# Reordering and pacing of the filler work that is interleaved with the attention units

A Trainium2 kernel in Tile, reviewed for correctness before it was run.

## The reference

~~~python
import numpy as np
import jax
import jax.numpy as jnp
def _softmax(x, axis=-1):
    return jax.nn.softmax(x, axis=axis)
def _gelu(x):
    return jax.nn.gelu(x, approximate=True)
def _silu(x):
    return jax.nn.silu(x)
def _sigmoid(x):
    return jax.nn.sigmoid(x)
def _layernorm(x, axis=-1, eps=1e-5):
    m = jnp.mean(x, axis=axis, keepdims=True)
    v = jnp.var(x, axis=axis, keepdims=True)
    return (x - m) / jnp.sqrt(v + eps)
def _scatter_add(tgt, idx, src, axis=0):
    return tgt.at[idx].add(src)
def _segment_sum(src, seg, n):
    return jax.ops.segment_sum(src, seg, n)
kernel_name = 'mk_conv_preact_d2_conv_nchw512_8a238e'
def setup_inputs(seed: int = 0):
    np.random.seed(seed)
    _w = jnp.asarray
    def _rec_inputs():
        import jax
        import jax.numpy as jnp
        _gk = jax.random.key(seed)
        x = -0.0002928 + 1 * jax.random.normal(jax.random.fold_in(_gk, 1), (8, 512, 32, 32), jnp.float32)
        return x
    x = _rec_inputs()
    def _L0_conv_setup():
        import jax, jax.numpy as jnp
        import numpy as np
        B, C1, C2, N, F, HEADS, E = (8, 512, 512, 2, 32, 4, 0.5)
        C = int(C2 * E)
        HD = C // HEADS
        BN_EPS = 0.001
        def conv2d(x, w, pad):
            return jax.lax.conv_general_dilated(x, w, (1, 1), [(pad, pad), (pad, pad)], dimension_numbers=('NCHW', 'OIHW', 'NCHW'))
        def bn_eval(x, p):
            g, b, m, v = p
            s = (g / jnp.sqrt(v + BN_EPS))[:, None, None]
            return (x - m[:, None, None]) * s + b[:, None, None]
        def cbs(x, w, p, pad):
            return jax.nn.silu(bn_eval(conv2d(x, w, pad), p))
        def bot_attention(x, qkv_w, rw, rh):
            b, c, h, w = x.shape
            hw = h * w
            qkv = conv2d(x, qkv_w, 0).reshape(b, 3, HEADS, HD, hw)
            q, k, v = (qkv[:, 0], qkv[:, 1], qkv[:, 2])
            r = (rw + rh).reshape(1, HEADS, HD, hw)
            logits = jnp.einsum('bhdi,bhdj->bhij', q, k + r) * HD ** (-0.5)
            a = jax.nn.softmax(logits, axis=-1)
            out = jnp.einsum('bhij,bhdj->bhdi', a, v)
            return out.reshape(b, c, h, w)
        key = jax.random.key(seed)
        ks = iter(jax.random.split(key, 32))
        def nrm(shape, s=0.05):
            return jax.random.normal(next(ks), shape, jnp.float32) * s
        def bnp(cc):
            return jnp.stack([1.0 + 0.1 * jax.random.normal(next(ks), (cc,), jnp.float32), 0.1 * jax.random.normal(next(ks), (cc,), jnp.float32), 0.1 * jax.random.normal(next(ks), (cc,), jnp.float32), 0.5 + jax.random.uniform(next(ks), (cc,), jnp.float32)])
        return {'x': jax.random.normal(next(ks), (B, C1, F, F), jnp.float32), 'cv1_w': nrm((2 * C, C1, 1, 1)), 'cv1_bn': bnp(2 * C), 'cv2_w': nrm((C2, (2 + N) * C, 1, 1)), 'cv2_bn': bnp(C2), 'm_cv1_w': nrm((N, C, C, 3, 3)), 'm_cv1_bn': jnp.stack([bnp(C) for _ in range(N)]), 'm_qkv_w': nrm((N, 3 * C, C, 1, 1)), 'm_rw': jax.random.normal(next(ks), (N, 1, HEADS, HD, 1, F), jnp.float32), 'm_rh': jax.random.normal(next(ks), (N, 1, HEADS, HD, F, 1), jnp.float32), 'm_cv2_w': nrm((N, C, C, 1, 1)), 'm_cv2_bn': jnp.stack([bnp(C) for _ in range(N)])}
    _L0_conv_all = _L0_conv_setup()
    _L0_conv_in = {k: v for k, v in _L0_conv_all.items() if k in ('cv1_w', 'cv1_bn', 'cv2_w', 'cv2_bn', 'm_cv1_w', 'm_cv1_bn', 'm_qkv_w', 'm_rw', 'm_rh', 'm_cv2_w', 'm_cv2_bn', )}
    del _L0_conv_all
    def _L1_conv_setup():
        import jax, jax.numpy as jnp
        import numpy as np
        B, C_IN, H, W_ = (16, 512, 96, 96)
        C_OUT, K, G = (512, 1, 16)
        STRIDE, PAD, DIL = (1, 0, 1)
        key = jax.random.key(seed)
        k1, k2, k3, k4 = jax.random.split(key, 4)
        x = jax.random.normal(k1, (B, C_IN, H, W_), dtype=jnp.float32)
        conv = jax.random.normal(k2, (C_OUT, C_IN, K, K), dtype=jnp.float32)
        S = jax.random.normal(k3, (C_IN, G), dtype=jnp.float32)
        T = jax.random.normal(k4, (C_OUT, G), dtype=jnp.float32)
        return {'x': x, 'conv': conv, 'S': S, 'T': T}
    _L1_conv_all = _L1_conv_setup()
    _L1_conv_in = {k: v for k, v in _L1_conv_all.items() if k in ('conv', 'S', 'T', )}
    del _L1_conv_all
    return {
        "x": x,
        "L0_conv_cv1_w": _L0_conv_in["cv1_w"],
        "L0_conv_cv1_bn": _L0_conv_in["cv1_bn"],
        "L0_conv_cv2_w": _L0_conv_in["cv2_w"],
        "L0_conv_cv2_bn": _L0_conv_in["cv2_bn"],
        "L0_conv_m_cv1_w": _L0_conv_in["m_cv1_w"],
        "L0_conv_m_cv1_bn": _L0_conv_in["m_cv1_bn"],
        "L0_conv_m_qkv_w": _L0_conv_in["m_qkv_w"],
        "L0_conv_m_rw": _L0_conv_in["m_rw"],
        "L0_conv_m_rh": _L0_conv_in["m_rh"],
        "L0_conv_m_cv2_w": _L0_conv_in["m_cv2_w"],
        "L0_conv_m_cv2_bn": _L0_conv_in["m_cv2_bn"],
        "L1_conv_conv": _L1_conv_in["conv"],
        "L1_conv_S": _L1_conv_in["S"],
        "L1_conv_T": _L1_conv_in["T"],
    }
def reference(x, L0_conv_cv1_w, L0_conv_cv1_bn, L0_conv_cv2_w, L0_conv_cv2_bn, L0_conv_m_cv1_w, L0_conv_m_cv1_bn, L0_conv_m_qkv_w, L0_conv_m_rw, L0_conv_m_rh, L0_conv_m_cv2_w, L0_conv_m_cv2_bn, L1_conv_conv, L1_conv_S, L1_conv_T):
    import jax
    import jax.numpy as jnp
    def _L0_conv_ref(x, cv1_w, cv1_bn, cv2_w, cv2_bn, m_cv1_w, m_cv1_bn, m_qkv_w, m_rw, m_rh, m_cv2_w, m_cv2_bn):
        import jax, jax.numpy as jnp
        import numpy as np
        B, C1, C2, N, F, HEADS, E = (8, 512, 512, 2, 32, 4, 0.5)
        C = int(C2 * E)
        HD = C // HEADS
        BN_EPS = 0.001
        def conv2d(x, w, pad):
            return jax.lax.conv_general_dilated(x, w, (1, 1), [(pad, pad), (pad, pad)], dimension_numbers=('NCHW', 'OIHW', 'NCHW'))
        def bn_eval(x, p):
            g, b, m, v = p
            s = (g / jnp.sqrt(v + BN_EPS))[:, None, None]
            return (x - m[:, None, None]) * s + b[:, None, None]
        def cbs(x, w, p, pad):
            return jax.nn.silu(bn_eval(conv2d(x, w, pad), p))
        def bot_attention(x, qkv_w, rw, rh):
            b, c, h, w = x.shape
            hw = h * w
            qkv = conv2d(x, qkv_w, 0).reshape(b, 3, HEADS, HD, hw)
            q, k, v = (qkv[:, 0], qkv[:, 1], qkv[:, 2])
            r = (rw + rh).reshape(1, HEADS, HD, hw)
            logits = jnp.einsum('bhdi,bhdj->bhij', q, k + r) * HD ** (-0.5)
            a = jax.nn.softmax(logits, axis=-1)
            out = jnp.einsum('bhij,bhdj->bhdi', a, v)
            return out.reshape(b, c, h, w)
        t = cbs(x, cv1_w, cv1_bn, 0)
        ys = [t[:, :C], t[:, C:]]
        for i in range(N):
            yi = ys[-1]
            z = cbs(yi, m_cv1_w[i], m_cv1_bn[i], 1)
            z = bot_attention(z, m_qkv_w[i], m_rw[i], m_rh[i])
            z = jax.nn.silu(bn_eval(conv2d(z, m_cv2_w[i], 0), m_cv2_bn[i]))
            ys.append(yi + z)
        return cbs(jnp.concatenate(ys, axis=1), cv2_w, cv2_bn, 0)
    def _L1_conv_ref(x, conv, S, T):
        import jax, jax.numpy as jnp
        import numpy as np
        B, C_IN, H, W_ = (16, 512, 96, 96)
        C_OUT, K, G = (512, 1, 16)
        STRIDE, PAD, DIL = (1, 0, 1)
        s_hat = jax.nn.softmax(S, axis=1)
        t_hat = jax.nn.softmax(T, axis=1)
        s = jnp.argmax(s_hat, axis=1)
        t = jnp.argmax(t_hat, axis=1)
        c_in = S.shape[0]
        c_out = T.shape[0]
        s_gain = s_hat[jnp.arange(c_in), s]
        t_gain = t_hat[jnp.arange(c_out), t]
        x_scaled = x * s_gain[None, :, None, None]
        mask = (t[:, None] == s[None, :]).astype(conv.dtype)
        w_eff = conv * t_gain[:, None, None, None] * mask[:, :, None, None]
        dense = jax.lax.conv_general_dilated(x_scaled, w_eff, window_strides=(STRIDE, STRIDE), padding=((PAD, PAD), (PAD, PAD)), rhs_dilation=(DIL, DIL), dimension_numbers=('NCHW', 'OIHW', 'NCHW'))
        p = jnp.argsort(t, stable=True)
        return dense[:, p[p]]
    def _gn(v, G=32, eps=1e-5):
        B_, C_, H_, W_ = v.shape
        g = v.reshape(B_, G, C_ // G, H_, W_)
        m = jnp.mean(g, axis=(2, 3, 4), keepdims=True)
        s = jnp.var(g, axis=(2, 3, 4), keepdims=True)
        return ((g - m) / jnp.sqrt(s + eps)).reshape(v.shape)
    def _ln_c(v, eps=1e-6):
        m = jnp.mean(v, axis=1, keepdims=True)
        s = jnp.var(v, axis=1, keepdims=True)
        return (v - m) / jnp.sqrt(s + eps)
    def _ln_t(v, eps=1e-5):
        m = jnp.mean(v, axis=-1, keepdims=True)
        s = jnp.var(v, axis=-1, keepdims=True)
        return (v - m) / jnp.sqrt(s + eps)
    def _to_tokens(v):
        B_, C_, H_, W_ = v.shape
        return v.reshape(B_, C_, H_ * W_).transpose(0, 2, 1)
    def _from_tokens(t, like):
        B_, C_, H_, W_ = like.shape
        return t.transpose(0, 2, 1).reshape(B_, C_, H_, W_)
    x = x + _L0_conv_ref(_gn(x), L0_conv_cv1_w, L0_conv_cv1_bn, L0_conv_cv2_w, L0_conv_cv2_bn, L0_conv_m_cv1_w, L0_conv_m_cv1_bn, L0_conv_m_qkv_w, L0_conv_m_rw, L0_conv_m_rh, L0_conv_m_cv2_w, L0_conv_m_cv2_bn)
    x = x + _L1_conv_ref(_gn(x), L1_conv_conv, L1_conv_S, L1_conv_T)
    return x
_drawn_inputs = setup_inputs
def setup_inputs(seed=0):
    import zlib
    import numpy as np
    out = dict(_drawn_inputs(seed))
    spreads = {}
    factors = {}
    for name, (base, spread) in spreads.items():
        noise = np.random.default_rng([zlib.crc32(name.encode()), seed]).standard_normal(out[name].shape)
        drawn = base * np.exp(spread * noise) if base else spread * noise
        out[name] = jnp.asarray(drawn.astype(out[name].dtype))
    for name, factor in factors.items():
        out[name] = (out[name] * factor).astype(out[name].dtype)
    return out
~~~

## The kernel before

This version deadlocked:

~~~text
DeadlockException: Deadlock detected!
Tile xr_0_0_0_3658 (needed by I-3659, InstDMACopy from kernel.py::57) is waiting for a slot of tag 'gr' of pool 'gr' (bufs=2); all of that tag's slots are held by res_0_1_0_3587, res_0_1_1_3620.
Tile w_cv2_0_0_2_3747 (needed by I-3748, InstDMACopy from kernel.py::57) is waiting for a slot of tag 'w' of pool 'wp' (bufs=4); all of that tag's slots are held by w_cv2_0_0_0_3660, w_cv2_0_0_1_3694, w_m2_0_1_3585, w_qkv_2_0_3440.
Tile q_2_0_3436 (needed by I-3472, InstActivation from kernel.py::247) is waiting for a slot of tag 'q' of pool 'qkvp' (bufs=2); all of that tag's slots are held by q_0_1_2049, q_1_1_2737.
Tile qk_2_0_1_0_1_3570 (needed by I-3571, InstMatmult from kernel.py::125) is waiting for a slot of tag 'bank' of pool 'ps_f' (bufs=3); all of that tag's slots are held by qk_2_0_0_0_0_3469, qk_2_0_0_0_1_3473, qk_2_0_1_0_0_3555.
Tile k_2_1_5137 (needed by I-5139, InstDMACopy from kernel.py::57) is waiting for a slot of tag 'k' of pool 'qkvp' (bufs=2); all of that tag's slots are held by k_2_0_3437, k_3_0_4310.
If the tiles on a line above must be live at the same time, raise bufs= for their tag or give some of them another tag.
  line 639, in kernel: with tile.TileContext(nc) as tc:
~~~

~~~python
from contextlib import ExitStack
import concourse.bass as bass
import concourse.tile as tile
from concourse import mybir
from concourse.bass import ts
from concourse.masks import make_identity
from concourse._compat import with_exitstack
F32 = mybir.dt.float32
AF = mybir.ActivationFunctionType
ALU = mybir.AluOpType
AX = mybir.AxisListType
PSUM = bass.MemoryType.PSUM
P = 128
NB = 8
CT = 4
IT = 2
F = 32
HW = F * F
HALF = 512
NBLK = 2
HD = 64
NG = 16
KT = 8
NGR = 17
BN_CV1, BN_CV2, BN_M1, BN_M2, BN_ALL = 0, 4, 8, 12, 16
@with_exitstack
def conv_preact_kernel(ctx: ExitStack, tc: tile.TileContext, x, cv1, cv2, mcv1, qkv, mcv2, bn, rw, rh, conv, s_in, t_in, out):
    nc = tc.nc
    stt = nc.vector.scalar_tensor_tensor
    def pool(name, bufs, **kw):
        return ctx.enter_context(tc.tile_pool(name=name, bufs=bufs, **kw))
    const = pool("const", 1)
    dram = pool("dram", 1, space=bass.MemoryType.DRAM)
    small = pool("small", 2)
    qkvp = pool("qkvp", 2)
    stp = pool("stp", 9)
    one = pool("one", 1)
    wp = pool("wp", 4)
    gx = pool("gx", 4)
    gy = pool("gy", 4)
    gr = pool("gr", 2)
    tp = pool("tp", 3)
    wt = pool("wt", 3)
    ps_l = pool("ps_l", 1, space=PSUM)
    ps_m = pool("ps_m", 1, space=PSUM)
    ps_o = pool("ps_o", 1, space=PSUM)
    ps_f = pool("ps_f", 3, space=PSUM)
    def pair(p, tag, name):
        return p.tile([P, 2, HALF], F32, tag=tag, name=name)
    def bank(name):
        return ps_f.tile([P, HALF], F32, tag="bank", name=name)
    def half_tile(name):
        return tp.tile([P, HALF], F32, tag="t", name=name)
    def flat(t):
        return t.rearrange("p a b -> p (a b)")
    def load(dst, src):
        nc.sync.dma_start(out=dst, in_=src)
    def weights(name, shape, src):
        t = wp.tile([P, *shape], F32, tag="w", name=name)
        load(t, src)
        return t
    bn_sb = const.tile([P, 4, BN_ALL], F32, name="bn_sb")
    s_sb = const.tile([P, 2, CT, NG], F32, name="s_sb")
    rw_sb = const.tile([P, NBLK, IT, F], F32, name="rw_sb")
    rh_sb = const.tile([P, NBLK, IT, F], F32, name="rh_sb")
    w_m1 = [[dram.tile([P, IT, IT, 3, P], F32, name=f"w_m1_{i}_{r}") for r in range(6)] for i in range(NBLK)]
    w_l1 = [dram.tile([P, CT, 256], F32, name=f"w_l1_{c}") for c in range(2)]
    r_dram = [dram.tile([P, IT, HW], F32, name=f"r_{i}") for i in range(NBLK)]
    y_dram = [[dram.tile([P, IT, HW], F32, name=f"y_{n}_{j}") for j in range(4)] for n in range(NB)]
    x2_dram = [dram.tile([P, 2, CT, HALF], F32, name=f"x2_{n}") for n in range(NB)]
    ident = const.tile([P, P], F32, name="ident")
    make_identity(nc, ident)
    ones = const.tile([P, P], F32, name="ones")
    nc.gpsimd.memset(ones, 1.0)
    mhalf = const.tile([P, BN_ALL], F32, name="mhalf")
    nc.gpsimd.memset(mhalf, -0.5)
    gmat = const.tile([P, P], F32, name="gmat")
    nc.gpsimd.memset(gmat, 1.0 / 16.0)
    g3 = gmat.rearrange("p (g e) -> p g e", e=16)
    nc.gpsimd.affine_select(out=g3, in_=g3, pattern=[[-16, 8], [0, 16]], compare_op=ALU.is_ge, fill=0.0, base=0, channel_multiplier=1)
    nc.gpsimd.affine_select(out=g3, in_=g3, pattern=[[16, 8], [0, 16]], compare_op=ALU.is_ge, fill=0.0, base=15, channel_multiplier=-1)
    ybuf = const.tile([P, IT, F + 4, F], F32, name="ybuf")
    nc.vector.memset(ybuf, 0.0)
    planes = [const.tile([P, NGR, F + 2], F32, name=f"plane{j}") for j in range(4)]
    for t in planes:
        nc.gpsimd.memset(t, 0.0)
    plane_count = [0]
    def y_rows(c, h):
        return ybuf[:, c, 1 + 16 * h : 17 + 16 * h].rearrange("p r x -> p (r x)")
    bn_s = const.tile([P, BN_ALL], F32, name="bn_s")
    bn_b = const.tile([P, BN_ALL], F32, name="bn_b")
    def bn_silu(dst, src, col):
        nc.scalar.activation(dst, src, AF.Silu, bias=bn_b[:, col : col + 1], scale=bn_s[:, col : col + 1])
    class GroupNorm:
        def __init__(self, name):
            self.name = name
            self.st = small.tile([P, CT, 2, 6], F32, tag="st", bufs=3, name=f"st_{name}")
        def stats(self, k, h, src):
            nc.vector.bn_stats(self.st[:, k, h], src)
        def mean(self):
            self.mv = small.tile([P, CT, 2], F32, tag="mv", name=f"mv_{self.name}")
            for k in range(CT):
                nc.vector.bn_aggr(self.mv[:, k], self.st[:, k].rearrange("p h s -> p (h s)"))
            ps = bank(f"gm_{self.name}")
            nc.tensor.matmul(ps[:, :CT], gmat, self.mv[:, :, 0], start=True, stop=True)
            self.gm = small.tile([P, CT], F32, tag="gm", name=f"gms_{self.name}")
            nc.vector.tensor_copy(self.gm, ps[:, :CT])
            self.d = small.tile([P, CT], F32, tag="gd", name=f"gd_{self.name}")
            nc.vector.tensor_tensor(self.d, self.mv[:, :, 0], self.gm, ALU.subtract)
            nc.vector.tensor_tensor(self.d, self.d, self.d, ALU.mult)
            nc.vector.tensor_tensor(self.d, self.d, self.mv[:, :, 1], ALU.add)
        def var(self):
            ps = bank(f"gv_{self.name}")
            nc.tensor.matmul(ps[:, :CT], gmat, self.d, start=True, stop=True)
            v = small.tile([P, CT], F32, tag="gv", name=f"gvs_{self.name}")
            nc.vector.tensor_scalar_add(v, ps[:, :CT], 1e-5)
            self.rstd = small.tile([P, CT], F32, tag="gr", name=f"gr_{self.name}")
            nc.gpsimd.tensor_tensor(self.rstd, v, mhalf[:, :CT], ALU.pow)
            self.off = small.tile([P, CT], F32, tag="go", name=f"go_{self.name}")
            stt(self.off, self.gm, -1.0, self.rstd, ALU.mult, ALU.mult)
        def apply(self, k, dst, src):
            nc.vector.tensor_scalar(dst, src, self.rstd[:, k : k + 1], self.off[:, k : k + 1], ALU.mult, ALU.add)
    def accumulate(ps, terms):
        for n, (w, moving) in enumerate(terms):
            nc.tensor.matmul(ps, w, moving, start=(n == 0), stop=(n == len(terms) - 1))
            if n % 2 and n < len(terms) - 1:
                yield 1.72
        yield 1.72 if len(terms) % 2 == 0 else 0.86
    class Image:
        def __init__(self, n):
            self.n = n
        def load_x(self):
            n = self.n
            self.gn0 = GroupNorm(f"a{n}")
            self.xs = {}
            for h in range(2):
                for kp in range(2):
                    t = pair(gx, "gx", f"x_{n}_{h}_{kp}")
                    load(t, x[n, kp, :, :, ts(h, HALF)])
                    for k in range(2):
                        self.gn0.stats(2 * kp + k, h, t[:, k])
                    self.xs[h, kp] = t
        def norm_x(self):
            self.gn0.mean()
            self.gn0.var()
            for (h, kp), t in self.xs.items():
                for k in range(2):
                    self.gn0.apply(2 * kp + k, t[:, k], t[:, k])
        def conv1(self, cp):
            n = self.n
            w = weights(f"w_cv1_{n}_{cp}", (CT, 256), cv1[cp])
            for h in range(2):
                for co in range(IT):
                    ps = bank(f"cv1_{n}_{cp}_{co}_{h}")
                    yield from accumulate(ps, [(w[:, k, ts(co, P)], self.xs[h, k // 2][:, k % 2]) for k in range(CT)])
                    dst = half_tile(f"y0_{n}_{co}_{h}") if cp == 0 else y_rows(co, h)
                    bn_silu(dst, ps, BN_CV1 + IT * cp + co)
                    load(y_dram[n][cp][:, co, ts(h, HALF)], dst)
        def conv3(self, i):
            n = self.n
            name = f"{n}_{i}"
            groups = ybuf.rearrange("p c r x -> p (c r x)").rearrange("p (g r x) -> p g r x", r=4, x=F)
            d = [groups[:, 0:NGR, r] for r in range(4)] + [groups[:, 1 : NGR + 1, r] for r in range(2)]
            def temp(nm):
                return wt.tile([P, NGR, F], F32, tag="wt", name=f"{nm}_{name}")
            def plane():
                plane_count[0] += 1
                return planes[plane_count[0] % 4]
            def inner(u):
                return u[:, :, 1 : F + 1]
            def product(r, u):
                w = weights(f"w_m1_{name}_{r}", (IT, IT, 3, P), w_m1[i][r])
                ps = bank(f"m1_{name}_{r}")
                terms = [(c, dx) for c in range(IT) for dx in range(3)]
                for co in range(IT):
                    for j, (c, dx) in enumerate(terms):
                        nc.tensor.matmul(
                            ps[:, ts(co, 256)].rearrange("p (t x) -> p t x", x=F),
                            w[:, co, c, dx],
                            u[:, 9 * c : 9 * c + 8, dx : dx + F],
                            start=(j == 0),
                            stop=(j == len(terms) - 1),
                        )
                        if j % 3 == 2 and (co, j) != (1, 5):
                            yield 1.33
                yield 1.33
                self.ps = ps
            z = self.z = qkvp.tile([P, IT, HW], F32, tag="z", bufs=1, name=f"z_{name}")
            y4 = z.rearrange("p c (t j x) -> p (c t) j x", j=4, x=F)
            y = [y4[:, :, j] for j in range(4)]
            def tx(ap):
                return ap.rearrange("p (g x) -> p g x", x=F)
            mm, ss, dd = (pair(gx, "gx", f"{q}_{name}") for q in ("mm", "ss", "dd"))
            a, b = temp("a"), temp("b")
            stt(a, d[2], -4.0, d[4], ALU.mult, ALU.add)
            stt(b, d[1], -4.0, d[3], ALU.mult, ALU.add)
            u1, u2 = plane(), plane()
            nc.vector.tensor_tensor(inner(u1), a, b, ALU.add)
            nc.vector.tensor_tensor(inner(u2), a, b, ALU.subtract)
            a, b = temp("a2"), temp("b2")
            nc.vector.tensor_tensor(a, d[4], d[2], ALU.subtract)
            nc.vector.tensor_tensor(b, d[3], d[1], ALU.subtract)
            u3, u4 = plane(), plane()
            stt(inner(u3), b, 2.0, a, ALU.mult, ALU.add)
            stt(inner(u4), b, -2.0, a, ALU.mult, ALU.add)
            yield from product(1, u1)
            nc.scalar.copy(mm[:, 0], self.ps)
            yield from product(2, u2)
            u0, u5 = plane(), plane()
            nc.gpsimd.tensor_tensor(inner(u0), d[0], d[2], ALU.subtract)
            nc.gpsimd.tensor_tensor(inner(u5), d[5], d[3], ALU.subtract)
            stt(inner(u0), inner(u0), 4.0, a, ALU.mult, ALU.add)
            stt(inner(u5), b, -4.0, inner(u5), ALU.mult, ALU.add)
            nc.vector.tensor_tensor(ss[:, 0], mm[:, 0], self.ps, ALU.add)
            nc.vector.tensor_tensor(dd[:, 0], mm[:, 0], self.ps, ALU.subtract)
            yield from product(3, u3)
            nc.scalar.copy(mm[:, 1], self.ps)
            yield from product(4, u4)
            nc.vector.tensor_tensor(ss[:, 1], mm[:, 1], self.ps, ALU.add)
            nc.vector.tensor_tensor(dd[:, 1], mm[:, 1], self.ps, ALU.subtract)
            stt(y[1], tx(dd[:, 1]), 2.0, tx(dd[:, 0]), ALU.mult, ALU.add)
            stt(y[2], tx(ss[:, 1]), 4.0, tx(ss[:, 0]), ALU.mult, ALU.add)
            nc.vector.tensor_tensor(ss[:, 0], ss[:, 0], ss[:, 1], ALU.add)
            stt(dd[:, 0], dd[:, 1], 8.0, dd[:, 0], ALU.mult, ALU.add)
            yield from product(0, u0)
            nc.vector.tensor_tensor(y[0], tx(self.ps), tx(ss[:, 0]), ALU.add)
            yield from product(5, u5)
            nc.vector.tensor_tensor(y[3], tx(self.ps), tx(dd[:, 0]), ALU.add)
            for co in range(IT):
                bn_silu(z[:, co], z[:, co], BN_M1 + IT * i + co)
        def project(self, i):
            name = f"{self.n}_{i}"
            z = self.z
            self.q = qkvp.tile([P, IT, HW], F32, tag="q", name=f"q_{name}")
            self.k = qkvp.tile([P, IT, HW], F32, tag="k", name=f"k_{name}")
            self.v = qkvp.tile([P, KT, 256], F32, tag="v", name=f"v_{name}")
            load(self.k, r_dram[i])
            w = weights(f"w_qkv_{name}", (IT, 768), qkv[i])
            for hp in range(IT):
                for sel in (1, 0):
                    for h in range(2):
                        ps = bank(f"qk_{name}_{hp}_{sel}_{h}")
                        yield from accumulate(
                            ps, [(w[:, c, ts(IT * sel + hp, P)], z[:, c, ts(h, HALF)]) for c in range(IT)]
                        )
                        if sel == 0:
                            nc.scalar.mul(self.q[:, hp, ts(h, HALF)], ps, HD**-0.5)
                        else:
                            dst = self.k[:, hp, ts(h, HALF)]
                            nc.vector.tensor_tensor(dst, ps, dst, ALU.add)
                if hp == 0:
                    for j2 in range(KT // 2):
                        ps = bank(f"v_{name}_{j2}")
                        for j in range(2):
                            for c in range(IT):
                                nc.tensor.matmul(
                                    ps[:, ts(j, 256)],
                                    z[:, c, ts(2 * j2 + j, P)],
                                    w[:, c, 512:768],
                                    start=(c == 0),
                                    stop=(c == IT - 1),
                                )
                        yield 1.77
                        nc.scalar.copy(flat(self.v[:, 2 * j2 : 2 * j2 + 2]), ps)
        def conv_m2(self, i):
            n = self.n
            name = f"{n}_{i}"
            w = weights(f"w_m2_{name}", (IT, 256), mcv2[i])
            q = self.q
            for h in range(2):
                res = pair(gr, "gr", f"res_{name}_{h}")
                load(res, y_dram[n][1 + i][:, :, ts(h, HALF)])
                for co in range(IT):
                    ps = bank(f"m2_{name}_{co}_{h}")
                    yield from accumulate(ps, [(w[:, c, ts(co, P)], q[:, c, ts(h, HALF)]) for c in range(IT)])
                    t = half_tile(f"m2s_{name}_{co}_{h}")
                    bn_silu(t, ps, BN_M2 + IT * i + co)
                    dst = y_rows(co, h) if i == 0 else res[:, co]
                    nc.vector.tensor_tensor(dst, res[:, co], t, ALU.add)
                    load(y_dram[n][2 + i][:, co, ts(h, HALF)], dst)
        def conv2(self, h):
            n = self.n
            if h == 0:
                self.gn1 = GroupNorm(f"b{n}")
            ys = []
            for j in range(4):
                t = pair(gy, "gy", f"y_{n}_{h}_{j}")
                load(t, y_dram[n][j][:, :, ts(h, HALF)])
                ys.append(t)
            for cp in range(2):
                res = pair(gr, "gr", f"xr_{n}_{h}_{cp}")
                load(res, x[n, cp, :, :, ts(h, HALF)])
                for c in range(2):
                    co = 2 * cp + c
                    w = weights(f"w_cv2_{n}_{h}_{co}", (2 * CT, P), cv2[co])
                    ps = bank(f"cv2_{n}_{h}_{co}")
                    yield from accumulate(ps, [(w[:, k], ys[k // 2][:, k % 2]) for k in range(2 * CT)])
                    t = half_tile(f"cv2s_{n}_{h}_{co}")
                    bn_silu(t, ps, BN_CV2 + co)
                    nc.vector.tensor_tensor(res[:, c], res[:, c], t, ALU.add)
                    self.gn1.stats(co, h, res[:, c])
                load(x2_dram[n][:, h, 2 * cp : 2 * cp + 2], res)
        def norm_x2(self):
            self.gn1.mean()
            self.gn1.var()
        def last(self, h):
            n = self.n
            x2, xn = [], []
            for kp in range(2):
                t = pair(gy, "gy", f"x2_{n}_{h}_{kp}")
                load(t, x2_dram[n][:, h, 2 * kp : 2 * kp + 2])
                u = pair(gy, "gy", f"xn_{n}_{h}_{kp}")
                for k in range(2):
                    self.gn1.apply(2 * kp + k, u[:, k], t[:, k])
                x2.append(t)
                xn.append(u)
            for cp in range(2):
                w = weights(f"w_l1_{n}_{h}_{cp}", (CT, 256), w_l1[cp])
                for c in range(2):
                    ps = bank(f"l1_{n}_{h}_{2 * cp + c}")
                    yield from accumulate(ps, [(w[:, k, ts(c, P)], xn[k // 2][:, k % 2]) for k in range(CT)])
                    nc.vector.tensor_tensor(x2[cp][:, c], ps, x2[cp][:, c], ALU.add)
                load(out[n, cp, :, :, ts(h, HALF)], x2[cp])
    class Unit:
        def __init__(self, im, i, hp, half):
            self.name = f"{im.n}_{i}_{hp}_{half}"
            self.im, self.hp, self.half = im, hp, half
            self.st, self.mx = [], None
        def begin(self):
            self.q, self.k, self.v = self.im.q, self.im.k, self.im.v
        def logits(self, t):
            if t == 0:
                self.begin()
            lg = pair(ps_l, "lg", f"lg_{self.name}_{t}")
            for h in range(2):
                r = slice(HD * h, HD * h + HD)
                nc.tensor.matmul(
                    lg[:, h], self.k[r, self.hp, ts(t, P)], self.q[r, self.hp, ts(self.half, HALF)], start=True, stop=True
                )
            st = pair(stp, "st", f"st_{self.name}_{t}")
            nc.scalar.copy(flat(st), flat(lg))
            self.st.append(st)
            if t == 1:
                self.mx = pair(one, "mx", f"mx_{self.name}")
                nc.vector.tensor_tensor(flat(self.mx), flat(self.st[0]), flat(lg), ALU.max)
            elif t > 1:
                nc.vector.tensor_tensor(flat(self.mx), flat(self.mx), flat(lg), ALU.max)
        def top(self):
            self.nm = small.tile([P, 2, 4], F32, tag="nm", name=f"nm_{self.name}")
            for h in range(2):
                mt = bank(f"mt_{self.name}_{h}").rearrange("p (c i) -> p c i", i=P)
                for c in range(4):
                    nc.tensor.transpose(mt[:, c], self.mx[:, h, ts(c, P)], ident)
                nc.vector.tensor_reduce(self.nm[:, h], mt, AX.X, ALU.max, negate=True)
        def spread(self):
            self.mb = pair(ps_m, "mb", f"mb_{self.name}")
            for h in range(2):
                for c in range(4):
                    nc.tensor.transpose(self.mb[:, h, ts(c, P)], self.nm[:, h, c : c + 1].to_broadcast([P, P]), ident)
        def soften(self, t):
            st = flat(self.st[t])
            nc.vector.tensor_tensor(st, st, flat(self.mb), ALU.add)
            nc.scalar.activation(st, st, AF.Exp)
            if t == 1:
                self.acc = pair(one, "acc", f"sum_{self.name}")
                nc.gpsimd.tensor_tensor(flat(self.acc), flat(self.st[0]), st, ALU.add)
            elif t > 1:
                nc.gpsimd.tensor_tensor(flat(self.acc), flat(self.acc), st, ALU.add)
        def values(self, t):
            if t == 0:
                self.po = ps_o.tile([P, HALF], F32, tag="po", name=f"po_{self.name}")
            for h in range(2):
                c0 = P * self.hp + HD * h
                nc.tensor.matmul(
                    self.po[HD * h : HD * h + HD],
                    self.v[:, t, c0 : c0 + HD],
                    self.st[t][:, h],
                    start=(t == 0),
                    stop=(t == KT - 1),
                )
        def finish(self):
            den = bank(f"den_{self.name}")
            for h in range(2):
                nc.tensor.matmul(den[HD * h : HD * h + HD], ones[:, :HD], self.acc[:, h], start=True, stop=True)
            rb = small.tile([P, HALF], F32, tag="rb", bufs=1, name=f"rb_{self.name}")
            nc.vector.reciprocal(rb, den)
            nc.vector.tensor_tensor(self.q[:, self.hp, ts(self.half, HALF)], self.po, rb, ALU.mult)
    def small_parameters():
        nc.scalar.dma_start(out=bn_sb, in_=bn)
        nc.scalar.dma_start(out=rw_sb, in_=rw)
        nc.scalar.dma_start(out=rh_sb, in_=rh)
        nc.scalar.dma_start(out=s_sb[:, 0], in_=s_in)
        nc.scalar.dma_start(out=s_sb[:, 1], in_=t_in)
        nc.vector.tensor_scalar_add(bn_b, bn_sb[:, 3], 1e-3)
        nc.gpsimd.tensor_tensor(bn_s, bn_b, mhalf, ALU.pow)
        nc.vector.tensor_tensor(bn_s, bn_s, bn_sb[:, 0], ALU.mult)
        nc.vector.tensor_tensor(bn_b, bn_sb[:, 2], bn_s, ALU.mult)
        nc.vector.tensor_tensor(bn_b, bn_sb[:, 1], bn_b, ALU.subtract)
    def positions(i):
        for hp in range(IT):
            t = pair(stp, "st", f"r_{i}_{hp}")
            nc.gpsimd.tensor_tensor(
                flat(t).rearrange("p (r c) -> p r c", c=F),
                rw_sb[:, i, hp].unsqueeze(1).to_broadcast([P, F, F]),
                rh_sb[:, i, hp].unsqueeze(2).to_broadcast([P, F, F]),
                ALU.add,
            )
            load(r_dram[i][:, hp], flat(t))
    def transform_weights(i):
        for co in range(IT):
            def piece(nm):
                return flat(pair(stp, "st", f"{nm}_{i}_{co}"))[:, : IT * 3 * P]
            w0, w1, w2 = (piece(f"raw{dy}") for dy in range(3))
            for dy, t in enumerate((w0, w1, w2)):
                load(t, mcv1[i, co, dy])
            a, e, g1, c, f, g3 = (piece(nm) for nm in ("ga", "ge", "g1", "gc", "gf", "g3"))
            nc.scalar.mul(a, w1, 1.0 / 6.0)
            nc.gpsimd.tensor_tensor(e, w0, w2, ALU.add)
            stt(g1, e, -1.0 / 6.0, a, ALU.mult, ALU.subtract)
            stt(e, e, -1.0 / 6.0, a, ALU.mult, ALU.add)
            nc.scalar.mul(a, w0, 0.25)
            nc.scalar.mul(c, w1, 1.0 / 12.0)
            stt(f, w0, 0.25, w2, ALU.mult, ALU.add)
            stt(g3, f, 1.0 / 6.0, c, ALU.mult, ALU.add)
            stt(f, f, 1.0 / 6.0, c, ALU.mult, ALU.subtract)
            for r, t in enumerate((a, g1, e, g3, f, w2)):
                load(w_m1[i][r][:, co].rearrange("p c t o -> p (c t o)"), t)
    def last_weights():
        weff = [pair(stp, "st", f"weff_{j}") for j in range(2)]
        for j in range(2):
            load(weff[j], conv[:, 2 * j : 2 * j + 2])
        scr = flat(pair(stp, "st", "scr")).rearrange("p (a k g) -> p a k g", a=8, g=NG)
        gi = scr[:, 0]
        gi_i = scr[:, 7].bitcast(mybir.dt.int32)
        nc.gpsimd.iota(gi_i, pattern=[[0, 2 * CT], [1, NG]], base=-NG, channel_multiplier=0)
        nc.vector.tensor_copy(gi, gi_i)
        full = [P, 2 * CT, NG]
        sc = s_sb.rearrange("p a k g -> p (a k) g")
        cols = small.tile([P, 4, 2 * CT], F32, tag="cols", bufs=1, name="cols")
        top, rsum, gain, idx = (cols[:, j] for j in range(4))
        def wide(v):
            return v.unsqueeze(2).to_broadcast(full)
        e, oh, lower = scr[:, 1], scr[:, 2], scr[:, 3]
        nc.vector.tensor_reduce(top, sc, AX.X, ALU.max)
        nc.vector.tensor_tensor(e, sc, wide(top), ALU.subtract)
        nc.scalar.activation(e, e, AF.Exp)
        nc.vector.tensor_reduce(rsum, e, AX.X, ALU.add)
        nc.vector.reciprocal(rsum, rsum)
        nc.vector.tensor_tensor(e, e, wide(rsum), ALU.mult)
        nc.vector.tensor_reduce(gain, e, AX.X, ALU.max)
        nc.vector.tensor_tensor(oh, e, wide(gain), ALU.is_equal)
        nc.vector.tensor_tensor(oh, oh, gi, ALU.mult)
        nc.vector.tensor_reduce(idx, oh, AX.X, ALU.min)
        nc.vector.tensor_tensor(oh, gi, wide(idx), ALU.is_equal)
        nc.vector.tensor_tensor(lower, gi, wide(idx), ALU.is_gt)
        oht = pair(stp, "st", "oht")[:NG]
        for a in range(2):
            ps = bank(f"oht_{a}")
            for k in range(CT):
                nc.tensor.transpose(ps[:NG, ts(k, P)], oh[:, CT * a + k], ident)
            nc.vector.tensor_copy(oht[:, a], ps[:NG])
        for k in range(CT):
            ps = bank(f"mask_{k}")
            nc.tensor.matmul(ps, oht[:, 1, ts(k, P)], oht[:, 0], start=True, stop=True)
            wk = weff[k // 2][:, k % 2]
            stt(wk, wk, gain[:, CT + k : CT + k + 1], ps, ALU.mult, ALU.mult)
        tri = small.tile([P, P], F32, tag="tri", bufs=1, name="tri")
        nc.gpsimd.affine_select(
            out=tri, in_=ones, pattern=[[1, P]], compare_op=ALU.is_gt, fill=0.0, base=0, channel_multiplier=-1
        )
        rank = small.tile([P, CT], F32, tag="rank", bufs=1, name="rank")
        for k in range(CT):
            ps = bank(f"rank_{k}")
            terms = [(ones, lower[:, CT + c]) for c in range(CT)] + [(ones, oh[:, CT + c]) for c in range(k)]
            terms.append((tri, oh[:, CT + k]))
            for n, (w, rhs) in enumerate(terms):
                nc.tensor.matmul(ps[:, :NG], w, rhs, start=(n == 0), stop=(n == len(terms) - 1))
            nc.vector.tensor_tensor(e[:, k], ps[:, :NG], oh[:, CT + k], ALU.mult)
        nc.vector.tensor_reduce(rank, e[:, :CT], AX.X, ALU.add)
        io = pair(stp, "st", "io")
        io_i = io[:, 1].bitcast(mybir.dt.int32)
        nc.gpsimd.iota(io_i, pattern=[[1, HALF]], base=0, channel_multiplier=0)
        nc.vector.tensor_copy(io[:, 0], io_i)
        perm = [pair(stp, "st", f"perm_{j}") for j in range(2)]
        for k in range(CT):
            nc.vector.tensor_scalar(perm[k // 2][:, k % 2], io[:, 0], rank[:, k : k + 1], None, ALU.is_equal)
        w1 = [pair(stp, "st", f"w1_{j}") for j in range(2)]
        for o in range(CT):
            ps = bank(f"w1_{o}")
            for k in range(CT):
                nc.tensor.matmul(
                    ps, perm[k // 2][:, k % 2, ts(o, P)], weff[k // 2][:, k % 2], start=(k == 0), stop=(k == CT - 1)
                )
            nc.vector.tensor_copy(w1[o // 2][:, o % 2], ps)
        for i in range(CT):
            ps = bank(f"w2_{i}")
            for k in range(CT):
                nc.tensor.matmul(
                    ps, w1[k // 2][:, k % 2, ts(i, P)], perm[k // 2][:, k % 2], start=(k == 0), stop=(k == CT - 1)
                )
            t = half_tile(f"wl_{i}")
            nc.vector.tensor_scalar(t, ps, gain[:, i : i + 1], None, ALU.mult)
            for c in range(2):
                load(w_l1[c][:, i], t[:, ts(c, 256)])
    images = [Image(n) for n in range(NB)]
    slots = []
    for p in range(0, NB, 2):
        slots += [(images[p], 0), (images[p + 1], 0), (images[p], 1), (images[p + 1], 1)]
    units = [Unit(im, i, hp, half) for im, i in slots for hp in range(IT) for half in range(2)]
    def run(g):
        for _ in g:
            pass
    def background(im):
        yield 28.0, im.conv2(0)
        yield 28.0, im.conv2(1)
        def tail(h):
            if h == 0:
                im.norm_x2()
            yield from im.last(h)
        yield 14.0, tail(0)
        yield 14.0, tail(1)
    queue = []
    def call(f, *a):
        f(*a)
        return
        yield
    def slot_filler(s):
        todo = []
        if s + 1 < len(slots):
            im, i = slots[s + 1]
            if i == 0:
                todo += [(0.0, call(im.load_x)), (0.0, call(im.norm_x))]
                todo += [(14.0, im.conv1(1)), (14.0, im.conv1(0))]
            else:
                todo += [(7.0, im.conv_m2(0))]
            todo += [(32.0, im.conv3(i)), (21.0, im.project(i))]
        if s > 0 and slots[s - 1][1] == 1:
            im = slots[s - 1][0]
            todo.append((7.0, im.conv_m2(1)))
            queue.extend(background(im))
        total = sum(c for c, _ in todo)
        target = 116.0 if s < len(slots) - 1 else 1e9
        extra = []
        while queue and total + queue[0][0] <= target + 10.0:
            c, g = queue.pop(0)
            extra.append((c, g))
            total += c
        if s + 1 < len(slots) and slots[s + 1][1] == 1 and extra:
            todo[1:1] = extra[:1]
            todo += extra[1:]
        else:
            todo += extra
        return total, todo
    small_parameters()
    images[0].load_x()
    transform_weights(0)
    images[0].norm_x()
    run(images[0].conv1(1))
    run(images[0].conv1(0))
    positions(0)
    last_weights()
    run(images[0].conv3(0))
    transform_weights(1)
    positions(1)
    run(images[0].project(0))
    for t in range(KT):
        units[0].logits(t)
    for s in range(len(slots)):
        total, todo = slot_filler(s)
        state = {"done": 0.0}
        def filler():
            for _, g in todo:
                for cost in g:
                    state["done"] += cost
                    yield
        fill = filler()
        def advance(share):
            while state["done"] < share * total:
                if next(fill, "end") == "end":
                    break
        steps = 4 * (KT + 2)
        for j in range(4):
            u = units[4 * s + j]
            nxt = units[4 * s + j + 1] if 4 * s + j + 1 < len(units) else None
            base = j * (KT + 2)
            u.top()
            advance((base + 1) / steps)
            u.spread()
            for t in range(KT):
                advance((base + 1.5 + t) / steps)
                u.soften(t)
                u.values(t)
                if nxt:
                    nxt.logits(t)
            u.finish()
            advance((base + KT + 2) / steps)
        for _ in fill:
            pass
    im = images[NB - 1]
    run(im.conv_m2(1))
    for _, g in list(queue) + list(background(im)):
        run(g)
def kernel(**inputs):
    import numpy as np
    import concourse.bacc as bacc
    from concourse.bass_utils import run_bass_kernel_spmd
    a = {k: np.asarray(v) for k, v in inputs.items()}
    def tiled(w):
        w = w.reshape(*w.shape[:-2], -1, P, w.shape[-1])
        return np.swapaxes(w, -3, -2)
    def bn_cols(p):
        return p.reshape(4, -1, P).transpose(2, 0, 1)
    def halves(w):
        return w.reshape(P, -1, 2, 256).transpose(2, 0, 1, 3)
    m1, m2 = a["L0_conv_m_cv1_bn"], a["L0_conv_m_cv2_bn"]
    bns = [a["L0_conv_cv1_bn"], a["L0_conv_cv2_bn"], *m1, *m2]
    taps = a["L0_conv_m_cv1_w"].reshape(NBLK, IT, P, IT, P, 3, 3).transpose(0, 1, 5, 4, 3, 6, 2)
    arrays = {
        "x": a["x"].reshape(NB, 2, 2, P, HW).transpose(0, 1, 3, 2, 4),
        "cv1": halves(tiled(a["L0_conv_cv1_w"][:, :, 0, 0].T)),
        "cv2": a["L0_conv_cv2_w"][:, :, 0, 0].reshape(CT, P, 2 * CT, P).transpose(0, 3, 2, 1),
        "mcv1": taps.reshape(NBLK, IT, 3, P, IT * 3 * P),
        "qkv": tiled(a["L0_conv_m_qkv_w"][:, :, :, 0, 0].transpose(0, 2, 1)),
        "mcv2": tiled(a["L0_conv_m_cv2_w"][:, :, :, 0, 0].transpose(0, 2, 1)),
        "bn": np.concatenate([bn_cols(p) for p in bns], axis=2),
        "rw": a["L0_conv_m_rw"].reshape(NBLK, IT, P, F).transpose(2, 0, 1, 3),
        "rh": a["L0_conv_m_rh"].reshape(NBLK, IT, P, F).transpose(2, 0, 1, 3),
        "conv": tiled(a["L1_conv_conv"][:, :, 0, 0]),
        "s": tiled(a["L1_conv_S"]),
        "t": tiled(a["L1_conv_T"]),
    }
    nc = bacc.Bacc("TRN2", target_bir_lowering=False, num_devices=1)
    given, args = {}, []
    for name, v in arrays.items():
        v = np.ascontiguousarray(v)
        given[f"in_{name}"] = v
        args.append(nc.dram_tensor(f"in_{name}", v.shape, mybir.dt.from_np(v.dtype), kind="ExternalInput").ap())
    args.append(nc.dram_tensor("out_0", (NB, 2, P, 2, HW), F32, kind="ExternalOutput").ap())
    with tile.TileContext(nc) as tc:
        conv_preact_kernel(tc, *args)
    r = run_bass_kernel_spmd(nc, [given], core_ids=[0])
    return r.results[0]["out_0"].transpose(0, 1, 3, 2, 4).reshape(NB, 512, F, F)
~~~

## The change

While the attention units of one slot run, a filler generator traces the convolutions that prepare the next slot. The change places the `conv_m2(1)` of the slot before ahead of `conv3` and `project`, so that its `q` tile is finished with before the new `q` is written. It also computes `needed`, the cost of the work the next slot depends on. `advance` is then driven so that this part is traced by 72% of the slot, before the next slot's first `logits` are emitted.

~~~diff
--- before.py
+++ after.py
@@ -532,13 +532,16 @@
                 todo += [(0.0, call(im.load_x)), (0.0, call(im.norm_x))]
                 todo += [(14.0, im.conv1(1)), (14.0, im.conv1(0))]
             else:
                 todo += [(7.0, im.conv_m2(0))]
-            todo += [(32.0, im.conv3(i)), (21.0, im.project(i))]
         if s > 0 and slots[s - 1][1] == 1:
             im = slots[s - 1][0]
             todo.append((7.0, im.conv_m2(1)))
             queue.extend(background(im))
+        if s + 1 < len(slots):
+            im, i = slots[s + 1]
+            todo += [(32.0, im.conv3(i)), (21.0, im.project(i))]
+        needed = sum(c for c, _ in todo)
         total = sum(c for c, _ in todo)
         target = 116.0 if s < len(slots) - 1 else 1e9
         extra = []
         while queue and total + queue[0][0] <= target + 10.0:
@@ -547,11 +550,12 @@
             total += c
         if s + 1 < len(slots) and slots[s + 1][1] == 1 and extra:
             todo[1:1] = extra[:1]
             todo += extra[1:]
+            needed += extra[0][0]
         else:
             todo += extra
-        return total, todo
+        return needed, total, todo
     small_parameters()
     images[0].load_x()
     transform_weights(0)
     images[0].norm_x()
@@ -565,18 +569,19 @@
     run(images[0].project(0))
     for t in range(KT):
         units[0].logits(t)
     for s in range(len(slots)):
-        total, todo = slot_filler(s)
+        needed, total, todo = slot_filler(s)
         state = {"done": 0.0}
         def filler():
             for _, g in todo:
                 for cost in g:
                     state["done"] += cost
                     yield
         fill = filler()
         def advance(share):
-            while state["done"] < share * total:
+            goal = max(share * total, min(1.0, share / 0.72) * needed + 0.1)
+            while state["done"] < goal:
                 if next(fill, "end") == "end":
                     break
         steps = 4 * (KT + 2)
         for j in range(4):
~~~

## The check

The check is the build for the chip, then a run in the instruction-level simulator with its race detector on. The run must end, and the outputs must be finite and agree with the reference within bounds. The ways it can end:

A. it passes
B. a data race: two accesses to the same memory (SBUF, PSUM or DRAM) that nothing orders, a PSUM bank conflict among them
C. a semaphore race: a wait that different increments can meet, or an increment or clear that is not ordered with a wait and can change what the wait sees
D. deadlock or hang: instructions wait on each other for ever, whether the build finds the cycle, the simulator stops, or the run times out
E. NaN or inf turns up in an output or on the way
F. wrong values: finite, but they differ from the reference by more than the check allows
G. a read of memory that was never written or still holds another tile's data, or an access out of bounds
H. the build refuses the kernel: no space, an operand or instruction that the hardware rules do not allow, or a check of the builder such as low-precision accumulation
I. the chip stops the program with an error

## The review, before the run

**Slots of `q`, `k`, `v` (the reported deadlock).** `q` has two buffers. `q` of slot s-1 is last read by `conv_m2`, and `q` of slot s+1 is first written in `project`; both are in the filler of slot s.
- When s+1 has i=1, slot s-1 is the same image with i=0, and `conv_m2(0)` is first in `todo`.
- When s+1 has i=0 and s ≥ 3, slot s-1 has i=1, and its `conv_m2(1)` is now appended before `project`.
- At most two `q` tiles are therefore live when a third is written.
- `k` of slot s is last read in j=2 and `v` in the last `values` of slot s, so two buffers suffice for each.

The other lines of the old report (`bank`, `gr`, `w`) follow from this one.

**Other tags, live tiles in program order.** If every count fits, program order is itself a valid schedule, because tiles of one tag are first written in order.
- `st` (9): at `nxt.logits(0)` the current unit still holds eight, since `st[0]` is read again in `soften(1)`. The new tile is the ninth. At t=1 six old plus two new remain.
- `bank` (3): one paused filler accumulation plus one of `mt`, `den` or a GroupNorm bank.
- `gx` (4): four `x` tiles until `conv1(0)` ends, then `mm`, `ss`, `dd`.
- `gy` (4): four `ys`, or two `x2` plus two `xn`.
- `gr`, `w`, `t`: one each, because the filler is sequential. `wt`: two of three. `z`: one, dead before the next `conv3`.
- GroupNorm `st` (3): `st_b` spans several slots beside one `st_a`, so two. The `rstd` and `off` tiles of `gn1` live from `tail(0)` to `tail(1)` with no other GroupNorm between.

**Pacing, the least trusted place.** `nxt.logits(0)` in j=3 binds `self.im.q` and reads it, so `project` must be completely traced, including the eviction after its last yield. The goal is already `needed + 0.1` at the end of j=2 (share 30/40 = 0.75 > 0.72).

The sums of actual yields are below the nominal costs:

| Work | Actual | Nominal |
|---|---|---|
| `conv1` | 13.76 | 14 |
| `conv_m2` | 6.88 | 7 |
| `conv3` | 24 × 1.33 = 31.92 | 32 |
| `project` | 13.76 + 7.08 = 20.84 | 21 |
| `conv2` | 27.52 | 28 |
| tail | 13.76 | 14 |

Finishing the needed part leaves `done` short of the goal. The loop must then resume past the last eviction, into an extra or to "end". In slot 0, 80.28 < 81.1; in slot 6, 87.16 < 88.1. The inserted `extra[:1]` precedes `conv3` and is counted by `needed += extra[0][0]`. In the last slot `needed` is 7.

**Shared buffers.** `ybuf` is written by `conv1(1)` or `conv_m2(0)` and read by `conv3`. The work now between them, `conv_m2(1)` or a background piece, does not write `ybuf`. `conv_m2(1)` captures its own image's `q`, and adjacent slots never share an image. The background's `conv2` is queued behind its `conv_m2(1)`, so `y_dram[n][3]` is written first. Planes rotate by four, and each is reused only after its product is traced.

**PSUM.** Two banks of `lg`, two of `mb`, one of `po` and three of `bank` make eight. The halves of `po` and `den` sit in different quadrants. The two `co` groups of a product run one after the other, so the second start clears only bits that are no longer needed, as the Trainium skill's PSUM page describes. No DVE instruction takes two PSUM inputs, and GpSimd touches none.

**SBUF.** The pools add to about 201 KiB per partition, under the usable 208 KiB that the skill's SBUF page gives.

**Numerics.** The F(4,3) input, weight and output transforms match the standard matrices. The softmax subtracts the true maximum, GroupNorm combines channel means and variances correctly, and rank and permutation give `p[p]`. Plane borders and `ybuf` padding are zeroed before use. All arithmetic is fp32.

Chances: A 83%, B 2%, C 1%, D 6%, E 1%, F 3%, G 2%, H 1%, I 1%.
Forecast: A

## The result

The version passed the check. It also gave the right result on a Trainium2 chip.

## Why

**Slots of `q`.** The earlier run names the broken place.
- `slots` begins (0,0), (1,0), (0,1), (1,1), (2,0). The filler of s=3 therefore prepared image 2 while the units of image 1 ran.
- In the old `todo`, `project` of image 2 stood before `conv_m2(1)` of image 0.
- The waiter is the first write of `q_2_0`, in `project`. It waited for a slot held by `q_0_1`, an older tile whose last readers are the `conv_m2(1)` matmuls, later in code.
- Those matmuls need a `bank` tile. The report shows all three held by `qk_2_0_0_0_0`, `qk_2_0_0_0_1` and `qk_2_0_1_0_0`. Their `sel` digit is 0, so each is to be evicted into `q_2_0`. That closes the cycle.

The change puts `todo.append((7.0, im.conv_m2(1)))` ahead of `todo += [(32.0, im.conv3(i)), (21.0, im.project(i))]`. The readers of `q` of slot s-1 now precede the first write of `q` of slot s+1, and two buffers suffice. Where slot s+1 has i=1, `conv_m2(0)` already stood first.

**Tracing `project` before its reader.** Tile orders accesses as the code emits them, so `nxt.logits(0)` must be emitted after the evictions into `q` and `k` that it reads.
- In s=0 the nominal total is 81. Before `project` the real yields add to 13.76 + 13.76 + 31.92 = 59.44.
- Under the old goal `share * total`, the last `advance` before `nxt.logits(0)` in j=3 has share 31.5/40, so the goal is 63.8.
- The third yield of `project` gives 59.44 + 5.16 = 64.60, and tracing stops there. The next line, `nc.scalar.mul(self.q[:, hp, ts(h, HALF)], ps, HD**-0.5)` for hp=0, h=0, is not yet traced.
- Unit 4 would thus have read that part of `q` before any write. This is a count, not run; the old build stopped at the deadlock.

The new goal is `max(share * total, min(1.0, share / 0.72) * needed + 0.1)`. At the end of j=2 the share is 0.75, so the goal is at least 81.1. The needed yields add to only 80.28, so the loop must resume past the last eviction.

**Costs that round upward.** Each nonzero nominal cost is slightly above its yields, for instance 21 against 20.84 for `project`. Nominal costs well below the yields would let tracing stop early. With extra work placed before `conv3` and not counted, as without `needed += extra[0][0]`, the `needed` term of the goal is lower by that item's 14 or 28. In those slots the total is 116, so `share * total` at 31.5/40 is 91.35, still above the real yields through `project`, which are at most 87.16. Neither was run.

**`ybuf` across the moved work.** `conv_m2(1)` now runs between `conv1(1)`, which fills `ybuf`, and `conv3`, which reads it. The line `dst = y_rows(co, h) if i == 0 else res[:, co]` keeps it off `ybuf` when i is 1. Writing `y_rows` in both cases would overwrite the next image's input.

**`y_dram` order.** `conv2` reads `y_dram[n][3]`, which `conv_m2(1)` writes. `queue.extend(background(im))` runs after the append, and extras follow it in `todo`, so the write is emitted first.

**Not settled.** No run shows the reordering without the pacing, or the pacing without the reordering. The pass shows that the other slot counts suffice, not how much room they have. That the `gr`, `w` and `k` lines of the old report are consequences of the same cycle fits their tile names and the pass, but no run isolates them.

## On a chip

The Trainium skill's page on ScalarE activation LUTs says that the hardware's `Silu` and `Exp` come from fitted tables that are not exact in fp32. Here the run on a Trainium2 chip gave the right result. Nothing shown gives the size of the error.

## The review in hindsight

The forecast was right. Two steps decided it: the count that "At most two `q` tiles are therefore live when a third is written", where the new tile has to be counted as one of the two, and the comparison of real yields with nominal costs, "80.28 < 81.1", which shows that the loop resumes past the last eviction.

There are real flaws. The review says that "`project` must be completely traced". The first unit of a slot has hp=0 and half=0, so `nxt.logits(0)` needs only the hp=0 evictions of `k` and the first half of `q`. The true margin is wider.

It also did not apply the old goal to slot 0, where 63.8 falls short of the first eviction into `q`. By that count the pacing is needed for correctness, though no run shows it. "The other lines of the old report (`bank`, `gr`, `w`) follow from this one" was stated without tracing the bank holders, though their names close the cycle. The SBUF total was given without its terms.

## What to carry to other kernels

When work for the next stage is interleaved with the current one, list for each tag the last reader of the oldest tile and the first write of the newest. The reader must come first in code order, or the other tags that the reader needs can close a cycle. When a cost budget decides how far a generator has been traced, add up its real yields and check that the budget forces it past the final statement before the consumer is emitted. A build that stops at a deadlock says nothing about faults that would show later, so check those separately.
